# A change to a kernel

A Trainium2 kernel in raw Bass. Each change is traced through the code before it is run; then its result is given, and at the end why.

## The inputs

The reference program's inputs, by name, type and shape:

~~~text
L0_attn_x: float32 [4, 1024, 256]
L0_attn_conv_w: float32 [256, 1, 4]
L0_attn_conv_b: float32 [256]
L0_attn_Win: float32 [256, 80]
L0_attn_b_in: float32 [80]
L0_attn_Wout: float32 [16, 256]
L0_attn_b_out: float32 [256]
L0_attn_A_log: float32 [16]
L0_ffn_gate_w: float32 [8, 256]
L0_ffn_gate_b: float32 [8]
L0_ffn_w1: float32 [8, 256, 1024]
L0_ffn_b1: float32 [8, 1024]
L0_ffn_w2: float32 [8, 1024, 256]
L0_ffn_b2: float32 [8, 256]
L1_attn_a: float32 [64, 64]
L1_attn_b: float32 [64, 64]
L1_attn_c: float32 [64, 64]
L1_ffn_w_gate: float32 [704, 256]
L1_ffn_w_up: float32 [704, 256]
L1_ffn_w_down: float32 [256, 704]
~~~

## The kernel

This version passes the check below. Parts that the changes do not touch are left out, as marked.

~~~python
from contextlib import ExitStack
import concourse.bass as bass
from concourse import mybir
F32 = mybir.dt.float32
I32 = mybir.dt.int32
U32 = mybir.dt.uint32
ALU = mybir.AluOpType
ACT = mybir.ActivationFunctionType
AX_X = mybir.AxisListType.X
P = 128
B, L, D = 4, 1024, 256
TB = L // P
NT = B * TB
KT = D // P
LN_EPS = 1e-5
NS = 16
TAPS = 4
PROJ = 3 * NS
E = 8
H = 1024
HT = H // P
SLOT_TILES = 2 * NT + E - 1
TAB = SLOT_TILES + 2
DUMMY = NT * P
XRING = 6
# ... lines 26 to 34 stand in the diff
VROWS = P
VLAST = 511
# ... lines 37 to 39 left out
FI = 704
FB = 16
# ... lines 42 to 47 left out
def build(nc, x, conv_w, conv_b, Win, b_in, Wout, b_out, A_log, gate_w, gate_b, w1, b1, w2, b2,
          ka, kb, kc, w_gate, w_up, w_down, out):
    ctx = ExitStack()
    with ctx:
        def sb(name, shape, dt=F32):
# ... lines 53 to 59 stand in the diff
        t_rows = nc.dram_tensor("t_rows", [P, NK, P], F32, kind="Internal").ap()
        w_rows = nc.dram_tensor("w_rows", [NK, P, KD], F32, kind="Internal").ap()
# ... lines 62 to 69 stand in the diff
        O_AT = W1_CUR + RAW + 2 * PAIRS * KD
        assert VROWS * (KD + 1) <= RAW + 2 * PAIRS * KD
        W1 = sb("W1", [P, O_AT + PAIRS * P])
        W2 = sb("W2", [P, E * HT * D])
        R = sb("R", [P, R_SIZE])
        X = sb("X", [P, NT, D])
        ident = sb("ident", [P, P])
        iota = sb("iota", [P, P])
        mv = sb("mv", [P, NT, 2])
        ve = sb("ve", [P, NT])
        rstd = sb("rstd", [P, NT])
        minus = sb("minus", [P, NT])
        stats = sb("stats", [P, 4, 6])
        neghalf = sb("neghalf", [P, 4])
        kac = sb("kac", [P, 2, KD])
        kk = sb("kk", [P, P])
# ... lines 86 to 91 stand in the diff
        def carve(region, at, *shape):
            n = 1
            for s in shape:
                n *= s
            v = region[:, at[0]:at[0] + n]
            at[0] += n
            if len(shape) > 1:
                names = "abcdef"[:len(shape)]
                v = v.rearrange("p (" + " ".join(names) + ") -> p " + " ".join(names),
                                **dict(zip(names, shape)))
# ... lines 102 to 116 stand in the diff
        xc = carve(W2, at, 2, KT, L)
        proj = carve(W2, at, NT, PROJ)
        assert at[0] <= E * HT * D
        at = [0]
        s_na, s_e, s_l, s_dA, s_Ab, s_Q, s_t1, s_t2 = [carve(W2, at, NT, NS) for _ in range(8)]
        at = [0]
        scanA = carve(R, at, L)
        scanC = carve(R, at, L)
        winr = carve(R, at, KT, 5 * NS)
# ... lines 126 to 137 left out
        woR = carve(R, at, D)
        gwr = carve(R, at, D)
        gwT = carve(R, at, KT, E)
# ... lines 141 to 147 stand in the diff
        kanorm = carve(R, at, KD)
        kmask = carve(R, at, 1)
        zero_rows = carve(R, at, D)
        before = carve(R, at, P)
# ... lines 152 to 154 left out
        at = [shared]
        r_p, r_t, r_oh1, r_oh2, r_p2, r_M, r_exc, r_slot = [carve(R, at, NT * E) for _ in range(8)]
        r_red = carve(R, at, 4, NT)
        r_s = carve(R, at, 2, NT)
        r_hi = carve(R, at, 2, NT)
        r_lo = carve(R, at, 2, NT)
        r_gate = carve(R, at, 2, NT)
        r_first = carve(R, at, E)
        r_tok = carve(R, at, NT)
        r_reset = carve(R, at, E, NT)
# ... lines 165 to 179 stand in the diff
        assert at[0] <= W1_CUR
        at = [W1_CUR]
        vw = carve(W1, at, VROWS, KD + 1)
        at = [W1_CUR]
# ... lines 184 to 187 left out
        at = [W1_CUR]
# ... lines 189 to 204 left out
        at = [0]
# ... lines 206 to 209 left out
        psum = [ctx.enter_context(nc.psum_tensor(f"bank{k}", [P, 2, 512], F32)) for k in range(4)]
        w1_cur = [W1[:, k * KT * H:(k + 1) * KT * H].rearrange("p (k n) -> p k n", k=KT) for k in range(2)]
        def bank(k):
            return psum[k // 2][:, k % 2, :]
        S = {}
        def s(name):
            if name not in S:
                S[name] = sem(name)
            return S[name]
# ... lines 219 to 223 left out
        def _(sp):
            sp.dma_start(cw, conv_w.rearrange("(k p) o t -> p k (o t)", p=P)).then_inc(s("consts_in"), 16)
            sp.dma_start(cb, conv_b.rearrange("(k p) -> p k", p=P), allow_slow_non_contiguous=True).then_inc(s("consts_in"), 16)
            sp.dma_start(X[:, 0:4, :], x_tiles[:, 0:4, :]).then_inc(s("x_in0"), 16)
            for k in range(KT):
# ... lines 229 to 234 stand in the diff
                sp.dma_start(X[:, 4 * g:4 * g + 4, :], x_tiles[:, 4 * g:4 * g + 4, :]).then_inc(s(f"x_in{g}"), 16)
            sp.dma_start(vw[NK:P, 0, 1:], kb).then_inc(s("late_in"), 16)
# ... lines 237 to 243 stand in the diff
                sp.dma_start(woR[32 * b:32 * b + NS, :], Wout).then_inc(s("wo_in"), 16)
# ... lines 245 to 257 stand in the diff
            for g in range(NT // 4):
# ... lines 259 to 269 stand in the diff
                if not first:
                    sp.wait_ge(s("h_done"), 2 * t - 2)
                sp.dma_start(w1_cur[k], rows).then_inc(s(f"w1_in{k}"), 16)
            sp.wait_ge(s("experts_ready"), 1)
# ... lines 274 to 299 left out
            for t in range(2, SLOT_TILES):
# ... lines 301 to 304 left out
                if t == 20:
                    sp.wait_ge(s("v_step"), 2 * half)
                    store_w(half).then_inc(s("w_stored1"), 16)
                    sp.dma_start(v_rows[0], vw[0:NK, half:P, 1:]).then_inc(s("v_stored0"), 16)
                    sp.wait_ge(s("kk_done"), P // 8)
# ... lines 310 to 316 stand in the diff
                    turn_direct((t - 24) // 2)
# ... lines 318 to 323 left out
                if t == 31:
                    sp.wait_ge(s("v_step"), 4 * half)
                    sp.dma_start(v_rows[1], vw[0:NK, half:P, 1:]).then_inc(s("v_stored1"), 16)
                if 41 <= t < 45:
                    load_carry(0, (t - 41) // 2, (t - 41) % 2 * (PAIRS // 2))
                if t == 50:
                    sp.wait_ge(s("v_step"), 8 * half)
                    sp.dma_start(v_rows[2], vw[0:NK, half:P, 1:]).then_inc(s("v_stored2"), 16)
# ... lines 332 to 345 left out
            sp.wait_ge(s("h_done"), 2 * SLOT_TILES)
# ... lines 347 to 349 left out
            sp.wait_ge(s("scattered0"), 16 * (SLOT_TILES // 2 + 1))
            sp.wait_ge(s("scattered1"), 16 * (SLOT_TILES // 2))
            for g in range(NT // 4):
                sp.dma_start(X[:, 4 * g:4 * g + 4, :], x2_tiles[:, 4 * g:4 * g + 4, :]).then_inc(s(f"x_in{g}"), 16)
            for n in range(2, BATCHES):
                load_in(n)
            with sp.Fori(0, NT) as i:
                sp.wait_ge(s("rows_done"), i + 1)
                sp.dma_start(out_tiles[:, bass.ds(i, 1), :], X[:, bass.ds(i, 1), :]).then_inc(s("stored"), 16)
            sp.wait_ge(s("stored"), 16 * NT)
# ... lines 360 to 365 stand in the diff
            nc.gpsimd.memset(xT[:, :, :, L + 1:L + 4], 0.0).then_inc(s("padded"), 1)
            nc.gpsimd.memset(xc[:, :, :, L - 1:L], 0.0).then_inc(s("padded"), 1)
# ... lines 368 to 375 left out
            nc.gpsimd.memset(kones, 1.0).then_inc(s("pool_consts"), 1)
            nc.gpsimd.memset(vw[:, :, 0:1], 0.0).then_inc(s("pool_consts"), 1)
            nc.gpsimd.memset(woR, 0.0).then_inc(s("wo_zero"), 1)
            nc.gpsimd.memset(ABC.rearrange("p a b c d -> p (a b c d)"), 0.0).then_inc(s("pool_step"), 1)
            pool.wait_ge(s("pool_step"), 3)
            nc.gpsimd.memset(ABC[:, 1, :, :, NS:NS + 1], 1.0).then_inc(s("abc_ones"), 1)
            nc.gpsimd.memset(ABC[:, 2, :, :, NS:NS + 1], 1.0).then_inc(s("abc_ones"), 1)
            nc.gpsimd.memset(zero_rows, 0.0).then_inc(s("rows_zero"), 1)
# ... lines 384 to 403 left out
            nc.gpsimd.memset(r_reset[:, :, 0:1], 0.0).then_inc(s("route_consts"), 1)
            def gather(t, k, own):
                nc.gpsimd.tensor_copy(gather_ids[k][:, :], table_id[:, bass.ds(t, 1)]).then_inc(s("gather_copied"), 1)
                pool.wait_ge(s("gather_copied"), own)
                pool.sem_inc(s("pool_passed"), 1)
# ... lines 409 to 411 left out
            def scatter_rows(t, k):
                nc.gpsimd.tensor_copy(scatter_ids[k][:, :], table_id[:, bass.ds(t, 1)]).then_inc(s("scatter_copied"), 1)
                pool.wait_ge(s("scatter_copied"), t + 1)
            def scatter(t, k):
                pool.wait_ge(s("y_ready"), t + 1)
                pool.sem_inc(s("pool_passed"), 1)
                pool.indirect_dma_start(out=x2_rows, in_=y_out[k], in_offset=None, compute_op=ALU.add,
# ... lines 419 to 433 stand in the diff
            def hand_over(t, k, landed):
                pool.wait_ge(s(f"scattered{k}"), landed)
                pool.sem_inc(s("y_free"), 1)
# ... lines 437 to 449 left out
            pool.wait_ge(s(f"gathered{SLOT_TILES % XRING}"), 16 * (ROUNDS + 1))
# ... lines 451 to 454 left out
            def link(ins):
                steps["n"] += 1
                ins.then_inc(s("pool_link"), 1)
                pool.wait_ge(s("pool_link"), steps["base"] + steps["n"])
# ... lines 459 to 463 left out
                pool.sem_inc(s("pool_passed"), 1)
# ... lines 465 to 508 left out
        def _(act):
            for name in ACT_CREDITS:
                act.sem_inc(s(name), 1)
# ... lines 512 to 514 left out
            for b in range(B):
# ... lines 516 to 521 stand in the diff
                                   bank(jj % 2).rearrange("p (k n) -> p k n", k=KT)).then_inc(s("xT_ready"), 1)
                act.wait_ge(s("xT_ready"), (b + 1) * (TB // 2))
                if b >= 2:
                    act.wait_ge(s("proj_done"), b - 1)
# ... lines 526 to 531 stand in the diff
            nc.scalar.activation(s_l, s_e, ACT.Ln, bias=1.0).then_inc(s("soft_log"), 1)
            act.wait_ge(s("dA_ready"), 1)
            nc.scalar.activation(s_Ab, s_dA, ACT.Exp).then_inc(s("Abar_ready"), 1)
# ... lines 535 to 578 stand in the diff
                e = expert(t)
                act.wait_ge(s("y_done"), t + 1)
                for hb in range(2):
                    act.wait_ge(s("h_done"), 2 * t + hb + 1)
                    for q in range(4 * hb, 4 * hb + 4):
                        last = nc.scalar.activation(hT[k][:, q, :], bank(2 + 2 * k + hb)[:, P * (q % 4):P * (q % 4 + 1)],
                                                    ACT.Relu, bias=b1T[:, bass.ds(e * HT + q, 1)])
                    last.then_inc(s("hT_ready"), 1)
            def x_cols(t, k):
                act.wait_ge(s("xg_used"), t + 1)
# ... lines 589 to 614 stand in the diff
                    act.wait_ge(s("wq_transposed"), n + 1)
                    n += 1
                    nc.scalar.copy(wguT[m][:, k, :], psum[1 + (n - 1) % 3].rearrange("p a n -> p (a n)")[:, 0:FI]
                                   ).then_inc(s("wqT_ready"), 1)
            for k in range(KT):
# ... lines 620 to 623 left out
                nc.scalar.copy(wdnT[0:FLAST, FT - 1, k * P:(k + 1) * P], src[0:FLAST, FT - 1, :]).then_inc(s("wqT_ready"), 1)
            for g in range(NT // 4):
                ln_apply(g, "ln2_root", "x2_ready", 3)
            for n in range(BATCHES):
                for m in range(SHIFTS + 1):
                    act.wait_ge(s("state_done"), (SHIFTS + 1) * n + m + 1)
                    nc.scalar.copy(carried[m][n % 2].rearrange("p q b j c -> p (q b j c)"),
                                   bank(n % 2)[:, 0:QUAD * B * CARRY * CH]).then_inc(s("state_read"), 1)
# ... lines 632 to 681 left out
        @block.tensor
# ... lines 683 to 691 stand in the diff
                        pe.wait_ge(s(f"x_in{(b * TB + 2 * jj) // 4}"), 16)
                    n = b * (TB // 2) + jj
                    if n >= 2:
                        pe.wait_ge(s("xT_ready"), n - 1)
                    for k in range(KT):
                        for j in range(2):
                            last = nc.tensor.transpose(bank(jj % 2)[:, 256 * k + P * j:256 * k + P * j + P],
                                                       X[:, b * TB + 2 * jj + j, k * P:(k + 1) * P], ident[:, :])
                    last.then_inc(s("x_transposed"), 1)
            def project(b):
                pe.wait_ge(s("convolved"), b + 1)
                if b == 0:
                    pe.wait_ge(s("w48_ready"), 1)
                if b >= 2:
                    pe.wait_ge(s("proj_read"), b - 1)
                for j in range(TB):
                    for k in range(KT):
                        last = nc.tensor.matmul(bank(4 + b % 2)[:, PROJ * j:PROJ * (j + 1)],
# ... lines 710 to 725 stand in the diff
            for kind in range(3):
                for j in range(TB):
                    last = nc.tensor.transpose(bank(2 * kind + j // 4)[:, P * (j % 4):P * (j % 4) + P],
                                               ABC[:, kind, j, :, :].rearrange("p b n -> p (b n)"), ident[:, :])
# ... lines 730 to 736 stand in the diff
                for i in range(4 * g, 4 * g + 4):
                    b, j = i // TB, i % TB
                    last = nc.tensor.matmul(psum[g % 2][:, (i % 4) // 2, 256 * (i % 2):256 * (i % 2) + 256],
# ... lines 740 to 792 stand in the diff
                    last = nc.tensor.transpose(bank(0)[:, P * kt:P * kt + P], xg[k][:, P * kt:P * kt + P], ident[:, :])
# ... lines 794 to 814 left out
            def expert(t):
                return pe.value_load(tile_expert[0:1, bass.ds(t, 1)], min_val=0, max_val=E - 1)
# ... lines 817 to 988 left out
        def _(dve):
# ... lines 990 to 992 left out
            def link(ins):
                chain[0] += 1
                ins.then_inc(s(scope["sem"]), 1)
                dve.wait_ge(s(scope["sem"]), scope["base"] + chain[0])
# ... lines 997 to 999 left out
            V.tensor_copy(ksum[:, 3:4], ksum[:, 0:1]).then_inc(s("ksum_ready"), 1)
# ... lines 1001 to 1008 left out
            V.tensor_scalar(w48b[:, :, NS:], w48b[:, :, NS:], 0.5, None, ALU.mult).then_inc(s("w48_ready"), 1)
            link(V.reciprocal(ksum[:, 1:2], ksum[:, 0:1]))
            V.tensor_scalar(kanorm, kar, ksum[:, 1:2], None, ALU.mult)
# ... lines 1012 to 1018 stand in the diff
            dve.wait_ge(s("a_exp"), 1)
# ... lines 1020 to 1036 left out
                last.then_inc(s("convolved"), 1)
            def proj_out(b):
# ... lines 1039 to 1044 stand in the diff
                proj_out(b - 1)
            proj_out(B - 1)
            dve.wait_ge(s("proj_read"), B)
# ... lines 1048 to 1053 left out
            V.tensor_copy(perm(2), tiles(proj[:, :, 2 * NS:])).then_inc(s("abc_ready"), 1)
# ... lines 1055 to 1065 left out
            V.tensor_tensor(perm(1), tiles(s_Q), tiles(proj[:, :, NS:2 * NS]), ALU.mult).then_inc(s("abc_ready"), 1)
            dve.wait_ge(s("scanA_ready"), 2)
            dve.wait_ge(s("abc_transposed"), 4)
            link(V.tensor_tensor_scan(scanC, scanA, psum[1][:, :, :].rearrange("p a n -> p (a n)"), 0.0, ALU.mult, ALU.add))
            dve.wait_ge(s("abc_transposed"), 6)
# ... lines 1071 to 1079 stand in the diff
                link(last)
# ... lines 1081 to 1083 left out
                V.tensor_scalar(ve[:, 4 * g:4 * g + 4], mv[:, 4 * g:4 * g + 4, 1], LN_EPS, None, ALU.add).then_inc(s(done), 1)
# ... lines 1085 to 1091 left out
            for g in range(NT // 4):
                ln1_in(g)
# ... lines 1094 to 1109 stand in the diff
                link(V.tensor_tensor(te(r_t), te(src), bt(r_gate[:, c, :]), ALU.is_equal))
                link(V.tensor_tensor(te(r_t), te(r_t), be(r_first), ALU.mult))
# ... lines 1112 to 1116 left out
            V.tensor_tensor(r_M, r_oh1, r_oh2, ALU.add).then_inc(s("picked"), 1)
# ... lines 1118 to 1130 left out
            for c, hot in enumerate((r_oh1, r_oh2)):
                link(V.tensor_tensor(r_t, hot, r_slot, ALU.mult))
# ... lines 1133 to 1165 stand in the diff
                    dve.wait_ge(s("v_step"), r + 1)
# ... lines 1167 to 1174 left out
                    V.scalar_tensor_tensor(out=vw[:, then, 1:], in0=a_1, scalar=vw[:, now, KD:KD + 1],
                                           in1=vw[:, now, 0:KD], op0=ALU.mult, op1=ALU.add).then_inc(s("v_step"), 1)
            def taps(c):
                dve.wait_ge(s("v_step"), 8 * c + 8)
                link(V.tensor_tensor(kprod, vw[:, 8 * c:8 * c + 8, 1:], c_1.unsqueeze(1).broadcast_to([P, 8, KD]), ALU.mult))
                V.tensor_reduce(kk[:, 8 * c:8 * c + 8], kprod, AX_X, ALU.add).then_inc(s("kk_done"), 1)
            def y_bias(t, k, e):
                dve.wait_ge(s("y_done"), t + 3)
                dve.wait_ge(s("y_free"), t + 1)
# ... lines 1184 to 1190 stand in the diff
                blocks = lambda v: v.rearrange("p (b f) -> p b f", f=FB)
                each = lambda v: v[0:n, 0:nb].unsqueeze(2).broadcast_to([n, nb, FB])
# ... lines 1193 to 1201 left out
                link(V.tensor_tensor(ww, ww, mm, ALU.add))
                link(V.tensor_tensor(ww, ww, mm, ALU.subtract))
# ... lines 1204 to 1210 stand in the diff
                    taps(t)
                elif t < 48:
# ... lines 1213 to 1374 left out
~~~

## The check

Each version is built for the chip and then run in the instruction-level simulator with its race detector on. The run must end, and the outputs must be finite and agree with the reference within bounds. A version can fail by a data race, a semaphore race, a deadlock, NaN or inf, wrong values, a read of memory that it has not written, or a refusal by the build. The simulator fills memory that was never written with NaN and refuses most reads of bytes that still belong to an earlier tile.

## Change 1, to the kernel above

~~~diff
--- before.py
+++ after.py
@@ -26,9 +26,8 @@
 ROUNDS = SLOT_TILES // XRING
 NK, KD = 64, 64
 CH = D // NK
-UNITS = 2 * NT
-LO_BUFS = 32
-LO_OF = ("pool", "act", "dve", "dve", "pool", "act", "dve", "dve")
+HOT = 8
+HOT_POOL = 6
 PAIRS = NK // 2
 QUAD = 4
 BATCHES = PAIRS // QUAD
@@ -53,7 +52,7 @@
             return ctx.enter_context(nc.sbuf_tensor(name, shape, dt))
         def sem(name):
             return ctx.enter_context(nc.semaphore(name))
-        x1_rows = nc.dram_tensor("x1_rows", [DUMMY + P, D + E], F32, kind="Internal").ap()
+        x1_rows = nc.dram_tensor("x1_rows", [DUMMY + P, D], F32, kind="Internal").ap()
         x2_rows = nc.dram_tensor("x2_rows", [DUMMY + P, D], F32, kind="Internal").ap()
         k_rows = nc.dram_tensor("k_rows", [NK, 2 * P], F32, kind="Internal").ap()
         o_rows = nc.dram_tensor("o_rows", [NK, KD + P], F32, kind="Internal").ap()
@@ -62,8 +61,7 @@
         v_rows = nc.dram_tensor("v_rows", [SHIFTS, NK, KD, KD], F32, kind="Internal").ap()
         x_tiles = x.rearrange("b (j p) d -> p (b j) d", p=P)
         out_tiles = out.rearrange("b (j p) d -> p (b j) d", p=P)
-        x1_tiles = x1_rows[0:DUMMY, 0:D].rearrange("(i p) d -> p i d", p=P)
-        p1_tiles = x1_rows[0:DUMMY, D:D + E].rearrange("(i p) d -> p i d", p=P)
+        x1_tiles = x1_rows[0:DUMMY, :].rearrange("(i p) d -> p i d", p=P)
         x2_tiles = x2_rows[0:DUMMY, :].rearrange("(i p) d -> p i d", p=P)
         W1_CUR = 2 * KT * H
         RAW = 2 * FT * D + KT * FI
@@ -86,6 +84,7 @@
         V_first = sb("V_first", [P, PAIRS, KD])
         b1T = sb("b1T", [P, E * HT])
         table_id = sb("table_id", [P, TAB], I32)
+        table_gate = sb("table_gate", [P, TAB])
         tile_expert = sb("tile_expert", [1, TAB], I32)
         gather_ids = [sb(f"gather_ids{s}", [P, 1], I32) for s in range(XRING)]
         scatter_ids = [sb(f"scatter_ids{s}", [P, 1], I32) for s in range(2)]
@@ -102,15 +101,15 @@
             return v
         at = [0]
         Xf = X[:, :, :].rearrange("p i d -> p (i d)")
-        xg = [carve(Xf, at, D + E) for _ in range(XRING)]
+        xg = [carve(Xf, at, D) for _ in range(XRING)]
         xgT = [carve(Xf, at, KT, P) for _ in range(2)]
         hT = [carve(Xf, at, HT, P) for _ in range(2)]
         y_out = [carve(Xf, at, D) for _ in range(2)]
         B2 = carve(Xf, at, E * D)
         wq_w, wq_m = carve(Xf, at, FI), carve(Xf, at, FI)
         kprod = carve(Xf, [at[0] - 2 * FI], 8, KD)
-        wq_max = carve(Xf, at, FI // FB)
-        wq_scale, wq_inv = [kk[:, k * (FI // FB):(k + 1) * (FI // FB)] for k in range(2)]
+        wq_max, wq_scale = [carve(Xf, at, FI // FB) for _ in range(2)]
+        wq_inv = kk[:, 0:FI // FB]
         assert at[0] <= NT * D
         at = [0]
         xT = carve(W2, at, 2, KT, L + 4)
@@ -141,7 +140,8 @@
         gbr = carve(R, at, E)
         b1r = carve(R, at, P)
         x1T = carve(R, at, 4, KT, P)
-        lgT = [scanA[:, 0:4 * P], scanA[:, 4 * P:]]
+        woT = scanA[:, 0:KT * P].rearrange("p (k n) -> p k n", k=KT)
+        woG, gsum = winr[:, 0, 0:E], winr[:, 1, 0:E]
         kar = carve(R, at, KD)
         ksum = carve(R, at, 8)
         kones = carve(R, at, P)
@@ -165,15 +165,15 @@
         r_ones = carve(R, at, P)
         r_e = carve(R, at, 4, E)
         r_dummy = carve(R, at, 1)
-        r_nlo = carve(R, at, 2, NT)
+        lo_cols = carve(R, at, 2, HOT // 2)
         r_tf = carve(R, at, 2, TAB)
         r_tx = carve(R, at, 2, TAB)
         assert at[0] <= R_SIZE, at[0]
+        at = [0]
+        hot_hi = [carve(R, at, 2, TAB) for _ in range(HOT)]
+        assert at[0] <= 2 * L
         x1T_flat = x1T.rearrange("p i k n -> p (i k n)")
-        hi_homes = ((V_first[:, :, :].rearrange("p h n -> p (h n)"), 28), (R[:, 0:2 * L], 28), (x1T_flat, 8))
-        hot_hi = [home[:, TAB * m:TAB * (m + 1)] for home, n in hi_homes for m in range(n)]
-        assert len(hot_hi) == UNITS
-        hot_lo = [W1[:, O_AT + P * m:O_AT + P * (m + 1)] for m in range(LO_BUFS)]
+        hot_lo = [x1T_flat[:, m * P:(m + 1) * P] for m in range(HOT)]
         T0 = R[:, 0:NK * P].rearrange("p (h n) -> p h n", h=NK)
         at = [0]
         G = carve(W1, at, NK, KD)
@@ -229,6 +229,7 @@
                 sp.dma_start(winr[:, k, :], Win[k * P:(k + 1) * P, :]).then_inc(s("consts_in"), 16)
             sp.dma_start(binr, b_in.rearrange("(a n) -> a n", a=1).broadcast_to([P, 5 * NS])).then_inc(s("consts_in"), 16)
             sp.dma_start(alog, A_log.rearrange("(a n) -> a n", a=1).broadcast_to([P, NS])).then_inc(s("consts_in"), 16)
+            sp.dma_start(gwr[0:E, :], gate_w).then_inc(s("gw_in"), 16)
             for k in range(2):
                 sp.dma_start(kar[k * NK:(k + 1) * NK, :], ka).then_inc(s("consts_in"), 16)
             for g in range(1, NT // 4):
@@ -237,7 +238,6 @@
             for k in range(2):
                 sp.dma_start(kac[k * NK:(k + 1) * NK, 1, :], kc).then_inc(s("late_in"), 16)
             sp.dma_start(gbr, gate_b.rearrange("(a n) -> a n", a=1).broadcast_to([P, E])).then_inc(s("late_in"), 16)
-            sp.dma_start(gwr[0:E, :], gate_w).then_inc(s("late_in"), 16)
             sp.dma_start(b1r[0:E * HT, :], b1.rearrange("e (q p) -> (e q) p", p=P)).then_inc(s("late_in"), 16)
             sp.wait_ge(s("wo_zero"), 1)
             for b in range(B):
@@ -245,13 +245,13 @@
                 sp.dma_start(woR[32 * b + NS:32 * b + NS + 1, :],
                              b_out.rearrange("(a n) -> a n", a=1)).then_inc(s("wo_in"), 16)
             sp.wait_ge(s("rows_zero"), 1)
-            sp.dma_start(x1_rows[DUMMY:DUMMY + P, 0:D], zero_rows).then_inc(s("x1_stored"), 16)
-            sp.dma_start(x1_rows[DUMMY:DUMMY + P, D:D + E], zero_rows[:, 0:E]).then_inc(s("x1_stored"), 16)
+            sp.dma_start(x1_rows[DUMMY:DUMMY + P, :], zero_rows).then_inc(s("x1_stored"), 16)
             sp.dma_start(x2_rows[DUMMY:DUMMY + P, :], zero_rows).then_inc(s("x1_stored"), 16)
             sp.dma_start(k_rows[:, 0:P], zero_rows[0:NK, 0:P]).then_inc(s("k_stored"), 16)
-            sp.wait_ge(s("late_in"), 16 * 6)
+            sp.wait_ge(s("late_in"), 16 * 5)
             sp.dma_start(o_rows[:, 0:KD], kac[0:NK, 1, :]).then_inc(s("k_stored"), 16)
             sp.wait_ge(s("abc_ready"), 3)
+            sp.wait_ge(s("logits_x"), B)
             for e in range(E):
                 sp.dma_start(W2[:, e * HT * D:(e + 1) * HT * D].rearrange("p (k n) -> p k n", k=HT),
                              w2[e].rearrange("(k p) n -> p k n", p=P)).then_inc(s("w2_in"), 16)
@@ -259,11 +259,8 @@
                 sp.wait_ge(s("x1_ready"), g + 1)
                 sp.dma_start(x1_tiles[:, 4 * g:4 * g + 4, :], X[:, 4 * g:4 * g + 4, :]).then_inc(s("x1_stored"), 16)
                 sp.dma_start(x2_tiles[:, 4 * g:4 * g + 4, :], X[:, 4 * g:4 * g + 4, :]).then_inc(s("x1_stored"), 16)
-            sp.wait_ge(s("x1_stored"), 16 * (3 + 2 * (NT // 4)))
-            sp.wait_ge(s("x1_transposed"), NT // 4)
+            sp.wait_ge(s("x1_stored"), 16 * (2 + 2 * (NT // 4)))
             sp.dma_start(B2, b2.rearrange("(a e) n -> a (e n)", a=1).broadcast_to([P, E * D])).then_inc(s("b2_in"), 16)
-            sp.wait_ge(s("probs_ready"), 1)
-            sp.dma_start(p1_tiles, r_p.rearrange("p (t e) -> p t e", e=E), allow_slow_non_contiguous=True).then_inc(s("p1_stored"), 16)
             def expert_up(t, k, first=False):
                 e = sp.value_load(tile_expert[0:1, bass.ds(t, 1)], min_val=0, max_val=E - 1)
                 rows = w1[bass.ds(e, 1)].rearrange("a (k p) n -> p (a k) n", p=P)
@@ -310,7 +307,6 @@
                     sp.dma_start(k_rows[:, P:2 * P], kk[NK:P, :]).then_inc(s("k_stored"), 16)
                     sp.dma_start(o_rows[:, KD:KD + P], kk[0:NK, :]).then_inc(s("k_stored"), 16)
                 if t == 24:
-                    sp.wait_ge(s("p1_stored"), 16)
                     sp.wait_ge(s("k_stored"), 16 * 4)
                     sp.wait_ge(s("v_stored0"), 16)
                 if 24 <= t < 40 and t % 2 == 0:
@@ -360,6 +356,7 @@
         @block.gpsimd
         def _(pool):
             pool.sem_inc(s("y_free"), 2)
+            pool.sem_inc(s("hot_lo_ready"), 1)
             nc.gpsimd.memset(ident[:, :], 0.0).then_inc(s("pool_step"), 1)
             nc.gpsimd.memset(before, 1.0).then_inc(s("pool_step"), 1)
             nc.gpsimd.memset(xT[:, :, :, 0:1], 0.0).then_inc(s("padded"), 1)
@@ -419,15 +416,17 @@
                                         out_offset=bass.IndirectOffsetOnAxis(ap=scatter_ids[k][:, :].bitcast(U32), axis=0)
                                         ).then_inc(s(f"scattered{k}"), 16)
             pool.wait_ge(s("places_ready"), 1)
-            for u in range(UNITS):
-                if LO_OF[u % 8] == "pool":
-                    if u >= LO_BUFS:
-                        pool.wait_ge(s("hot_used"), u - LO_BUFS + 1)
-                    nc.gpsimd.tensor_scalar(hot_lo[u % LO_BUFS], iota[:, :], r_lo[:, u % 2, u // 2:u // 2 + 1], None,
-                                            ALU.is_equal).then_inc(s("pool_lo"), 1)
+            with pool.Fori(0, NT - HOT // 2 + 1, HOT // 2) as i2:
+                pool.wait_ge(s("hot_lo_ready"), HOT_POOL * i2 + 1)
+                nc.gpsimd.tensor_copy(lo_cols, r_lo[:, :, bass.ds(i2, HOT // 2)]).then_inc(s("lo_copied"), HOT // 2)
+                pool.wait_ge(s("lo_copied"), i2 + HOT // 2)
+                for m in range(HOT_POOL):
+                    pool.wait_ge(s("hot_used"), 2 * i2 + (m + 1))
+                    pool.sem_inc(s("pool_passed"), 1)
+                    nc.gpsimd.tensor_scalar(hot_lo[m], iota[:, :], lo_cols[:, m % 2, m // 2:m // 2 + 1], None,
+                                            ALU.is_equal).then_inc(s("hot_lo_ready"), HOT // 2)
             pool.wait_ge(s("table_ready"), 1)
-            pool.wait_ge(s("x1_stored"), 16 * (3 + 2 * (NT // 4)))
-            pool.wait_ge(s("p1_stored"), 16)
+            pool.wait_ge(s("x1_stored"), 16 * (2 + 2 * (NT // 4)))
             for q in range(XRING):
                 gather(q, q, q + 1)
             scatter_rows(0, 0)
@@ -516,6 +515,7 @@
                 m = b % 2
                 if b >= 2:
                     act.wait_ge(s("convolved"), b - 1)
+                    act.wait_ge(s("logits_x"), b - 1)
                 for jj in range(TB // 2):
                     act.wait_ge(s("x_transposed"), b * (TB // 2) + jj + 1)
                     nc.scalar.copy(xT[:, m, :, 1 + 256 * jj:257 + 256 * jj],
@@ -526,6 +526,8 @@
                 for k in range(KT):
                     nc.scalar.activation(xc[:, m, k, 0:L - 1], xT[:, m, k, 0:L - 1], ACT.Identity, bias=cb[:, k:k + 1],
                                          scale=cw[:, k, 0:1]).then_inc(s("first_tap"), 1)
+            act.wait_ge(s("wo_turned"), 1)
+            nc.scalar.copy(woT.rearrange("p k n -> p (k n)"), bank(3)[:, 0:KT * P]).then_inc(s("woT_ready"), 1)
             act.wait_ge(s("soft_arg"), 1)
             nc.scalar.activation(s_e, s_na, ACT.Exp).then_inc(s("act_step"), 1)
             act.wait_ge(s("act_step"), 1)
@@ -535,44 +537,16 @@
             for k in range(2):
                 act.wait_ge(s("abc_transposed"), k + 1)
                 nc.scalar.copy(scanA[:, 512 * k:512 * k + 512], bank(k)).then_inc(s("scanA_ready"), 1)
-            def logits_out(g):
-                act.wait_ge(s("logits_turned"), g + 1)
-                if g >= 2:
-                    act.wait_ge(s("logits_done"), g - 1)
-                nc.scalar.copy(lgT[g % 2][0:E, :], bank(7)[0:E, :]).then_inc(s("lgT_ready"), 1)
             def ln_apply(g, root, done, n=4):
                 act.wait_ge(s(root), g + 1)
                 for j in range(4 * g, 4 * g + n):
                     last = nc.scalar.activation(X[:, j, :], X[:, j, :], ACT.Identity, bias=minus[:, j:j + 1],
                                                 scale=rstd[:, j:j + 1])
                 last.then_inc(s(done), 1)
-            def x1_out(g):
-                act.wait_ge(s("x1_transposed"), g + 1)
-                if g:
-                    act.wait_ge(s("logits_turned"), g)
-                nc.scalar.copy(x1T.rearrange("p i k n -> p (i k n)"),
-                               psum[2][:, :, :].rearrange("p a n -> p (a n)")).then_inc(s("x1T_ready"), 1)
-            for g in range(NT // 4 + 2):
-                if g < NT // 4:
-                    ln_apply(g, "ln1_root", "x1_ready")
-                if g >= 1 and g < NT // 4 + 1:
-                    x1_out(g - 1)
-                if g >= 2:
-                    logits_out(g - 2)
+            for g in range(NT // 4):
+                ln_apply(g, "ln1_root", "x1_ready")
             act.wait_ge(s("centered"), 1)
             nc.scalar.activation(r_t, r_p, ACT.Exp).then_inc(s("route_exp"), 1)
-            act.wait_ge(s("places_ready"), 1)
-            acts = [u for u in range(UNITS) if LO_OF[u % 8] == "act"]
-            for n, u in enumerate(acts):
-                if u >= LO_BUFS:
-                    act.wait_ge(s("hot_used"), u - LO_BUFS + 1)
-                nc.scalar.activation(hot_lo[u % LO_BUFS], iota[:, :], ACT.Square,
-                                     bias=r_nlo[:, u % 2, u // 2:u // 2 + 1]).then_inc(s("act_square"), 1)
-                if n % 2 == 1:
-                    act.wait_ge(s("act_square"), n + 1)
-                    for v in acts[n - 1:n + 1]:
-                        nc.scalar.activation(hot_lo[v % LO_BUFS], hot_lo[v % LO_BUFS], ACT.Relu, bias=1.0,
-                                             scale=-1.0).then_inc(s("act_lo"), 1)
             def expert(t):
                 return act.value_load(tile_expert[0:1, bass.ds(t, 1)], min_val=0, max_val=E - 1)
             def relu(t, k):
@@ -589,26 +563,20 @@
                 if not isinstance(t, int) or t > 1:
                     act.wait_ge(s("h_done"), 2 * t - 2)
                 nc.scalar.copy(xgT[k].rearrange("p k n -> p (k n)"), bank(0)[:, 0:D]).then_inc(s("xgT_ready"), 1)
-            def scale(t, q):
-                e = expert(t)
+            def scale(t, k):
                 act.wait_ge(s("y_biased"), t + 2)
-                nc.scalar.activation(y_out[q % 2], y_out[q % 2], ACT.Copy,
-                                     scale=xg[q][:, bass.ds(D + e, 1)]).then_inc(s("y_ready"), 1)
+                nc.scalar.activation(y_out[k], y_out[k], ACT.Copy,
+                                     scale=table_gate[:, bass.ds(t, 1)]).then_inc(s("y_ready"), 1)
             act.wait_ge(s("table_ready"), 1)
             x_cols(0, 0)
             x_cols(1, 1)
             relu(0, 0)
-            with act.Fori(0, ROUNDS) as i:
-                for q in range(XRING):
-                    t = i * XRING + q
-                    relu(t + 1, 1 - q % 2)
-                    x_cols(t + 2, q % 2)
-                    scale(t, q)
-            for t in range(ROUNDS * XRING, SLOT_TILES):
-                if t + 1 < SLOT_TILES:
-                    relu(t + 1, 1 - t % 2)
-                    x_cols(t + 2, t % 2)
-                scale(t, t % XRING)
+            with act.Fori(0, SLOT_TILES - 2, 2) as t2:
+                for k in range(2):
+                    relu(t2 + k + 1, 1 - k)
+                    x_cols(t2 + k + 2, k)
+                    scale(t2 + k, k)
+            scale(SLOT_TILES - 1, 0)
             n = 0
             for m in range(2):
                 for k in range(KT):
@@ -683,9 +651,10 @@
         def _(pe):
             for name in PE_CREDITS:
                 pe.sem_inc(s(name), 1)
+            pe.sem_inc(s("hot_used"), HOT)
             pe.wait_ge(s("pool_consts"), 6)
             pe.wait_ge(s("ksum_ready"), 1)
-            nc.tensor.matmul(bank(6)[:, 0:1], kones[0:NK, :], ksum[0:NK, 3:4], start=True, stop=True).then_inc(s("kmean_done"), 1)
+            nc.tensor.matmul(bank(2)[:, 0:1], kones[0:NK, :], ksum[0:NK, 3:4], start=True, stop=True).then_inc(s("kmean_done"), 1)
             def x_turned(b):
                 for jj in range(TB // 2):
                     if jj % 2 == 0:
@@ -710,16 +679,47 @@
                                                 xc[:, b % 2, k, P * j:P * (j + 1)], w48b[:, k, :],
                                                 start=(k == 0), stop=(k == KT - 1))
                 last.then_inc(s("proj_done"), 1)
+            def gate_turned():
+                pe.wait_ge(s("gw_in"), 16)
+                for k in range(KT):
+                    last = nc.tensor.transpose(bank(7)[:, P + k * E:P + (k + 1) * E], gwr[0:E, k * P:(k + 1) * P], ident[0:E, 0:E])
+                last.then_inc(s("gwT_done"), 1)
+            def logits_in(b):
+                pe.wait_ge(s("xT_ready"), (b + 1) * (TB // 2))
+                pe.wait_ge(s("gwT_ready"), 1)
+                for j in range(TB):
+                    i = b * TB + j
+                    for k in range(KT):
+                        last = nc.tensor.matmul(bank(6)[:, E * i:E * (i + 1)], xT[:, b % 2, k, 1 + P * j:1 + P * (j + 1)],
+                                                gwT[:, k, :], start=(i == 0 and k == 0), stop=False, skip_group_check=True)
+                last.then_inc(s("logits_x"), 1)
+            def out_turned():
+                pe.wait_ge(s("wo_in"), 16 * 2 * B)
+                for k in range(KT):
+                    last = nc.tensor.transpose(bank(3)[:, k * P:(k + 1) * P], woR[:, k * P:(k + 1) * P], ident[:, :])
+                last.then_inc(s("wo_turned"), 1)
             x_turned(0)
-            for b in range(1, B):
-                x_turned(b)
-                project(b - 1)
-            project(B - 1)
-            pe.wait_ge(s("late_in"), 16 * 6)
-            for k in range(KT):
-                last = nc.tensor.transpose(bank(6)[:, k * E:(k + 1) * E], gwr[0:E, k * P:(k + 1) * P], ident[0:E, 0:E])
-            last = nc.tensor.transpose(bank(7)[:, 0:E * HT], b1r[0:E * HT, :], ident[0:E * HT, 0:E * HT])
-            last.then_inc(s("gwT_done"), 1)
+            gate_turned()
+            x_turned(1)
+            logits_in(0)
+            project(0)
+            logits_in(1)
+            x_turned(2)
+            project(1)
+            x_turned(3)
+            out_turned()
+            logits_in(2)
+            project(2)
+            logits_in(3)
+            project(3)
+            pe.wait_ge(s("late_in"), 16 * 5)
+            nc.tensor.transpose(bank(7)[:, 0:E * HT], b1r[0:E * HT, :], ident[0:E * HT, 0:E * HT])
+            pe.wait_ge(s("woT_ready"), 1)
+            for at_, left in ((E * HT, woT), (E * HT + E, None)):
+                for k in range(KT):
+                    last = nc.tensor.matmul(bank(7)[:, at_:at_ + E], kones if left is None else left[:, k, :], gwT[:, k, :],
+                                            start=(k == 0), stop=(k == KT - 1), skip_group_check=True)
+            last.then_inc(s("woG_done"), 1)
             pe.wait_ge(s("abc_ones"), 2)
             pe.wait_ge(s("abc_ready"), 3)
             pe.wait_ge(s("proj_read"), B)
@@ -730,7 +730,6 @@
                     if j % 4 == 3:
                         last.then_inc(s("abc_transposed"), 1)
             pe.wait_ge(s("scanC_ready"), 2)
-            pe.wait_ge(s("wo_in"), 16 * 2 * B)
             def out_rows(g):
                 if g >= 2:
                     pe.wait_ge(s("y1_read"), g - 1)
@@ -740,53 +739,28 @@
                                             scanC[32 * b:32 * b + NS + 1, P * j:P * (j + 1)],
                                             woR[32 * b:32 * b + NS + 1, :], start=True, stop=True)
                 last.then_inc(s("y1_done"), 1)
-            def gate_rows(g):
-                pe.wait_ge(s("x1_ready"), g + 1)
-                if g:
-                    pe.wait_ge(s("x1T_ready"), g)
-                for i in range(4):
-                    for k in range(KT):
-                        last = nc.tensor.transpose(psum[2][:, i // 2, 256 * (i % 2) + P * k:256 * (i % 2) + P * k + P],
-                                                   X[:, 4 * g + i, P * k:P * (k + 1)], ident[:, :])
-                last.then_inc(s("x1_transposed"), 1)
             def logits(g):
-                pe.wait_ge(s("x1T_ready"), g + 1)
-                if g:
-                    pe.wait_ge(s("lgT_ready"), g)
-                for k in range(KT):
-                    last = nc.tensor.matmul(bank(7)[0:E, :].rearrange("p (i n) -> p i n", i=4), gwT[:, k, :],
-                                            x1T[:, :, k, :], start=(k == 0), stop=(k == KT - 1))
-                last.then_inc(s("logits_turned"), 1)
-            def logits_back(g):
-                pe.wait_ge(s("lgT_ready"), g + 1)
-                for i in range(4):
-                    last = nc.tensor.transpose(bank(6)[:, E * (4 * g + i):E * (4 * g + i + 1)],
-                                               lgT[g % 2][0:E, P * i:P * (i + 1)], ident[0:E, 0:E])
+                for i in range(4 * g, 4 * g + 4):
+                    b, j = i // TB, i % TB
+                    last = nc.tensor.matmul(bank(6)[:, E * i:E * (i + 1)], scanC[32 * b:32 * b + NS + 1, P * j:P * (j + 1)],
+                                            woG[32 * b:32 * b + NS + 1, :], start=False, stop=True, skip_group_check=True)
                 last.then_inc(s("logits_done"), 1)
-            pe.wait_ge(s("gwT_ready"), 1)
-            for g in range(NT // 4 + 4):
-                if g < NT // 4:
-                    out_rows(g)
-                if 2 <= g < NT // 4 + 2:
-                    gate_rows(g - 2)
-                if 3 <= g < NT // 4 + 3:
-                    logits(g - 3)
-                if g >= 4:
-                    logits_back(g - 4)
+            out_rows(0)
+            pe.wait_ge(s("woG_ready"), 1)
+            for g in range(NT // 4):
+                if g + 1 < NT // 4:
+                    out_rows(g + 1)
+                logits(g)
             pe.wait_ge(s("picked"), 1)
             nc.tensor.matmul(bank(0)[:, 0:NT * E], before, r_M, start=True, stop=True).then_inc(s("ranks_done"), 1)
             nc.tensor.matmul(bank(1)[:, 0:NT * E], r_ones, r_M, start=True, stop=True).then_inc(s("ranks_done"), 1)
-            count = {"pool": 0, "act": 0, "dve": 0}
-            for u in range(UNITS):
-                lo = LO_OF[u % 8]
-                count[lo] += 1
-                if lo == "pool":
-                    pe.wait_ge(s("pool_lo"), count[lo])
-                elif lo == "act":
-                    pe.wait_ge(s("act_lo"), count[lo])
-                pe.wait_ge(s("hot_ready"), u + 1)
-                nc.tensor.matmul(bank(2)[:, 0:TAB], hot_lo[u % LO_BUFS], hot_hi[u], start=(u == 0), stop=(u == UNITS - 1)
-                                 ).then_inc(s("hot_used"), 1)
+            with pe.Fori(0, NT - HOT // 2 + 1, HOT // 2) as i2:
+                for c in range(HOT):
+                    if c < HOT_POOL:
+                        pe.wait_ge(s("hot_lo_ready"), HOT_POOL * i2 + (HOT // 2 * (c + 1) + 1))
+                    pe.wait_ge(s("hot_ready"), 2 * i2 + (c + 1))
+                    nc.tensor.matmul(bank(2)[:, 0:2 * TAB], hot_lo[c], hot_hi[c].rearrange("p a n -> p (a n)"),
+                                     start=False, stop=False, skip_group_check=True).then_inc(s("hot_used"), 1)
             def x_rows(t, k, m):
                 pe.wait_ge(s(f"gathered{k}"), m * 16)
                 for kt in range(KT):
@@ -1012,7 +986,7 @@
             a_1, c_1 = kac[:, 0, :], kac[:, 1, :]
             link(V.tensor_copy(a_1, kar))
             dve.wait_ge(s("kmean_done"), 1)
-            link(V.tensor_scalar(kmask.bitcast(I32), bank(6)[:, 0:1], 1.0 / NK, 1e-4, ALU.mult, ALU.is_gt))
+            link(V.tensor_scalar(kmask.bitcast(I32), bank(2)[:, 0:1], 1.0 / NK, 1e-4, ALU.mult, ALU.is_gt))
             link(V.copy_predicated(a_1, kmask.bitcast(I32).broadcast_to([P, KD]), kanorm))
             link(V.tensor_copy(vw[0:NK, 0, 1:], kac[0:NK, 0, :]))
             dve.wait_ge(s("pool_consts"), 6)
@@ -1039,6 +1013,8 @@
                 dve.wait_ge(s("proj_done"), b + 1)
                 V.tensor_tensor(proj[:, b * TB:(b + 1) * TB, :], bank(4 + b % 2)[:, 0:TB * PROJ].rearrange("p (j n) -> p j n", n=PROJ),
                                 bin48.unsqueeze(1).broadcast_to([P, TB, PROJ]), ALU.add).then_inc(s("proj_read"), 1)
+            dve.wait_ge(s("gwT_done"), 1)
+            V.tensor_copy(gwT.rearrange("p k n -> p (k n)"), bank(7)[:, P:P + KT * E]).then_inc(s("gwT_ready"), 1)
             convolve(0)
             for b in range(1, B):
                 convolve(b)
@@ -1071,9 +1047,10 @@
             for k in range(2):
                 V.tensor_tensor(scanC[:, 512 * k:512 * k + 512], scanC[:, 512 * k:512 * k + 512], bank(4 + k),
                                 ALU.mult).then_inc(s("scanC_ready"), 1)
-            dve.wait_ge(s("gwT_done"), 1)
+            dve.wait_ge(s("woG_done"), 1)
             V.tensor_copy(b1T[:, :], bank(7)[:, 0:E * HT])
-            V.tensor_copy(gwT.rearrange("p k n -> p (k n)"), bank(6)[:, 0:KT * E]).then_inc(s("gwT_ready"), 1)
+            V.tensor_copy(woG, bank(7)[:, E * HT:E * HT + E])
+            V.tensor_copy(gsum, bank(7)[:, E * HT + E:E * HT + 2 * E]).then_inc(s("woG_ready"), 1)
             def ln_var(g, done):
                 for j in range(4):
                     last = V.bn_stats(stats[:, j, :], X[:, 4 * g + j, :])
@@ -1094,16 +1071,20 @@
             te = lambda v: v.rearrange("p (t e) -> p t e", e=E)
             bt = lambda v: v.unsqueeze(2).broadcast_to([P, NT, E])
             be = lambda v: v.unsqueeze(1).broadcast_to([P, NT, E])
+            dve.wait_ge(s("ln1_root"), NT // 4)
+            dve.wait_ge(s("late_in"), 16 * 5)
+            dve.wait_ge(s("route_consts"), 5)
+            link(V.tensor_tensor(te(r_t), be(gsum), bt(minus[:, :]), ALU.mult))
+            V.tensor_tensor(te(r_t), te(r_t), be(gbr), ALU.add)
             dve.wait_ge(s("logits_done"), NT // 4)
-            dve.wait_ge(s("route_consts"), 5)
-            link(V.tensor_tensor(te(r_p), te(bank(6)[:, 0:NT * E]), be(gbr), ALU.add))
+            link(V.tensor_tensor(te(r_p), te(bank(6)[:, 0:NT * E]), bt(rstd[:, :]), ALU.mult))
+            link(V.tensor_tensor(r_p, r_p, r_t, ALU.add))
             link(V.tensor_reduce(r_red[:, 0, :], te(r_p), AX_X, ALU.max))
             V.tensor_tensor(te(r_p), te(r_p), bt(r_red[:, 0, :]), ALU.subtract).then_inc(s("centered"), 1)
             dve.wait_ge(s("route_exp"), 1)
             link(V.tensor_reduce(r_red[:, 1, :], te(r_t), AX_X, ALU.add))
             link(V.reciprocal(r_red[:, 1, :], r_red[:, 1, :]))
-            V.tensor_tensor(te(r_p), te(r_t), bt(r_red[:, 1, :]), ALU.mult).then_inc(s("probs_ready"), 1)
-            dve.wait_ge(s("probs_ready"), 1)
+            link(V.tensor_tensor(te(r_p), te(r_t), bt(r_red[:, 1, :]), ALU.mult))
             src = r_p
             for c, hot in enumerate((r_oh1, r_oh2)):
                 link(V.tensor_reduce(r_gate[:, c, :], te(src), AX_X, ALU.max))
@@ -1133,33 +1114,30 @@
                 link(V.tensor_reduce(r_s[:, c, :], te(r_t), AX_X, ALU.add))
             link(V.tensor_scalar(r_hi, r_s, 1.0 / P, -(P - 1.0) / (2 * P), ALU.mult, ALU.add))
             link(V.tensor_scalar(r_hi, r_hi, RINT, RINT, ALU.add, ALU.subtract))
-            V.scalar_tensor_tensor(out=r_lo, in0=r_hi, scalar=-float(P), in1=r_s, op0=ALU.mult, op1=ALU.add)
-            V.scalar_tensor_tensor(out=r_nlo, in0=r_hi, scalar=float(P), in1=r_s, op0=ALU.mult, op1=ALU.subtract
+            V.scalar_tensor_tensor(out=r_lo, in0=r_hi, scalar=-float(P), in1=r_s, op0=ALU.mult, op1=ALU.add
                                    ).then_inc(s("places_ready"), 1)
-            dve.wait_ge(s("places_ready"), 1)
-            def expert_of(e):
-                dve.wait_ge(s("expert_step"), e)
-                if e == 0:
-                    V.tensor_scalar(r_tx[:, 0, :], iota[:, 0:TAB], r_e[:, 1, 0:1], None, ALU.is_ge).then_inc(s("expert_step"), 1)
-                elif e < E - 1:
-                    V.scalar_tensor_tensor(out=r_tx[:, e % 2, :], in0=iota[:, 0:TAB], scalar=r_e[:, 1, e:e + 1],
-                                           in1=r_tx[:, 1 - e % 2, :], op0=ALU.is_ge, op1=ALU.add).then_inc(s("expert_step"), 1)
-                else:
-                    V.tensor_copy(tile_expert[:, :], r_tx[0:1, (E - 2) % 2, :]).then_inc(s("experts_ready"), 1)
-            for u in range(UNITS):
-                i, c = u // 2, u % 2
-                if LO_OF[u % 8] == "dve":
-                    if u >= LO_BUFS:
-                        dve.wait_ge(s("hot_used"), u - LO_BUFS + 1)
-                    V.tensor_scalar(hot_lo[u % LO_BUFS], iota[:, :], r_lo[:, c, i:i + 1], None, ALU.is_equal)
-                V.tensor_scalar(hot_hi[u], iota[:, 0:TAB], r_hi[:, c, i:i + 1], r_tok[:, i:i + 1],
-                                ALU.is_equal, ALU.mult).then_inc(s("hot_ready"), 1)
-                if 4 <= u < 4 + E:
-                    expert_of(u - 4)
-            dve.wait_ge(s("hot_used"), UNITS)
-            tab = bank(2)[:, 0:TAB]
-            link(V.tensor_scalar(r_tf[:, 1, :], tab, 0.0, r_dummy, ALU.is_equal, ALU.mult))
-            link(V.scalar_tensor_tensor(out=r_tf[:, 0, :], in0=tab, scalar=-1.0, in1=r_tf[:, 1, :], op0=ALU.add, op1=ALU.add))
+            link(V.tensor_scalar(r_tx[:, 0, :], iota[:, 0:TAB], r_e[:, 1, 0:1], None, ALU.is_ge))
+            for e in range(1, E - 1):
+                link(V.scalar_tensor_tensor(out=r_tx[:, e % 2, :], in0=iota[:, 0:TAB], scalar=r_e[:, 1, e:e + 1],
+                                            in1=r_tx[:, 1 - e % 2, :], op0=ALU.is_ge, op1=ALU.add))
+            V.tensor_copy(tile_expert[:, :], r_tx[0:1, (E - 2) % 2, :]).then_inc(s("experts_ready"), 1)
+            link(V.memset(bank(2)[:, 0:2 * TAB], 0.0))
+            with dve.Fori(0, NT - HOT // 2 + 1, HOT // 2) as i2:
+                for m in range(HOT):
+                    i, c = i2 + m // 2, m % 2
+                    dve.wait_ge(s("hot_used"), 2 * i2 + (m + 1))
+                    if m >= HOT_POOL:
+                        V.tensor_scalar(hot_lo[m], iota[:, :], r_lo[:, c, bass.ds(i, 1)], None, ALU.is_equal)
+                    V.tensor_scalar(hot_hi[m][:, 0, :], iota[:, 0:TAB], r_hi[:, c, bass.ds(i, 1)],
+                                    r_tok[:, bass.ds(i, 1)], ALU.is_equal, ALU.mult)
+                    V.tensor_scalar(hot_hi[m][:, 1, :], iota[:, 0:TAB], r_hi[:, c, bass.ds(i, 1)],
+                                    r_gate[:, c, bass.ds(i, 1)], ALU.is_equal, ALU.mult).then_inc(s("hot_ready"), 1)
+            dve.wait_ge(s("hot_used"), 2 * NT + HOT)
+            tab = bank(2)[:, 0:2 * TAB].rearrange("p (a n) -> p a n", a=2)
+            V.tensor_copy(table_gate[:, :], tab[:, 1, :])
+            link(V.tensor_copy(r_tf[:, 0, :], tab[:, 0, :]))
+            link(V.tensor_scalar(r_tf[:, 1, :], r_tf[:, 0, :], 0.0, r_dummy, ALU.is_equal, ALU.mult))
+            link(V.scalar_tensor_tensor(out=r_tf[:, 0, :], in0=r_tf[:, 0, :], scalar=-1.0, in1=r_tf[:, 1, :], op0=ALU.add, op1=ALU.add))
             V.tensor_copy(table_id[:, :], r_tf[:, 0, :]).then_inc(s("table_ready"), 1)
             def v_steps(lo, hi):
                 for r in range(lo, min(hi, VLAST)):
@@ -1184,7 +1162,7 @@
                 V.tensor_tensor(y_out[k], bank(6)[:, 0:D], B2[:, bass.ds(e * D, D)], ALU.add).then_inc(s("y_biased"), 1)
             def expert(t):
                 return dve.value_load(tile_expert[0:1, bass.ds(t, 1)], min_val=0, max_val=E - 1)
-            dve.wait_ge(s("x1_stored"), 16 * (3 + 2 * (NT // 4)))
+            dve.wait_ge(s("x1_stored"), 16 * (2 + 2 * (NT // 4)))
             dve.wait_ge(s("b2_in"), 16)
             def quantize(dst, src, n, w):
                 nb = w // FB
@@ -1204,7 +1182,7 @@
                 return V.tensor_tensor(blocks(dst), blocks(ww), each(q_scale), ALU.mult)
             prep = [(wgu[m][0:(P if r < FT - 1 else FLAST), r, :], P if r < FT - 1 else FLAST, D)
                     for m in range(2) for r in range(FT)] + [(wdn[:, k, FHALF * a:FHALF * (a + 1)], P, FHALF) for k in range(KT) for a in range(2)]
-            dve.wait_ge(s("late_in"), 16 * 6)
+            dve.wait_ge(s("late_in"), 16 * 5)
             for t in range(SLOT_TILES):
                 if t < 16:
                     v_steps(8 * t, 8 * t + 8)
~~~

### Trace

1. The diff, in order.
- Constants: UNITS, LO_BUFS and LO_OF go; HOT = 8 and HOT_POOL = 6 come.
- DRAM: x1_rows narrows to D columns and p1_tiles goes.
- SBUF: table_gate is added; xg is D wide; wq_scale moves into X; woT lies over scanA; woG and gsum lie over winr; lo_cols replaces r_nlo; hot_hi sits in R[0:2L] and hot_lo in x1T.
- SP: gwr gets gw_in; late_in falls to 5; x1_stored falls to 2+16; the W2 load waits for logits_x; p1 traffic goes.
- Pool: a credit on hot_lo_ready, and a loop for hot_lo.
- ACT: a logits_x wait, the woT copy, no x1T or lgT copies, no hot_lo share, scale by table_gate in a Fori.
- PE: kmean in bank 2, gate and out transposes in banks 7 and 3, logits in bank 6, a looped table matmul in bank 2.
- DVE: gwT is read early, woG and gsum are copied, logits use rstd and minus, and the table loop runs with a PSUM memset.

2. Sizes. SLOT_TILES = 2*32+7 = 71 and TAB = 73. hot_hi takes 8*2*73 = 1168 columns, below 2L = 2048. hot_lo takes 8*128 = 1024, exactly x1T's 4*2*128. In X the carves run 6*256 = 1536, 2048, 4096, 4608, 6656, 8064, then 88 more give 8152 of 8192. kprod starts at 8064-1408 = 6656, over wq_w as before. R loses 64 columns and gains 8.

3. DMA counts. late_in: kb 1, kc 2, gbr 1, b1r 1 make 5, matching 16*5. x1_stored: two zero-row stores and 2*8 tile stores make 18, matching 16*(2+8*2). gw_in is one DMA, and `pe.wait_ge(s("gw_in"), 16)` matches.

4. Can the front part deadlock? PE runs x_turned(0), gate_turned, x_turned(1), logits_in(0), project(0), logits_in(1), x_turned(2). DVE blocks on gwT_done before convolve(0); PE reaches gate_turned needing, once `pool_consts` and `ksum_ready` are met, only ACT copies of batch 0 and the DMAs. ACT at b=2 needs convolved 1 and logits_x 1; logits_in(0) precedes x_turned(2). At b=3 it needs logits_x 2, and logits_in(1) also precedes x_turned(2). Inside x_turned(2), n=10 needs xT_ready 9, ACT's first copy of b=2, which is free by then. x_turned(3) at n=14 needs xT_ready 13, so convolved 2 and ACT's b=2 taps, which need proj_done 1; all lie earlier. out_turned waits wo_in, which rests on wo_zero alone. project(2) needs proj_read 1, from proj_out(0). No cycle.

5. Is xT still alive when s_na and its neighbours overwrite W2 from column 0? Their DVE writes follow `dve.wait_ge(s("proj_read"), B)`, hence proj_done 4, signalled by project(3), after logits_in(3) on PE. MATMULs complete in program order, so the reads are over. The W2 load also has `logits_x` >= B.

6. Bank 6 bits. Only i=0, k=0 has start=True; it clears the whole bank. Each other tile's k=0 meets clear bits and overwrites, k=1 adds, and the later scanC*woG matmul adds again. Does something clear bank 6 between? The ABC transposes use banks 0 to 5, out_rows uses psum[0] and psum[1], woG uses bank 7, and kmean has moved to bank 2. The bits survive.

7. Bank 7. gwT columns 128..143 are copied before gwT_ready, which logits_in waits for, so the later b1r transpose does not meet the read. The woG group at 64..71 is finished before gsum's start=True at 72..79 clears bits; data stays. DVE reads after woG_done. For bank 3, PE waits woT_ready before reusing it, and scanA is rewritten only after abc_transposed, which follows the woG matmuls.

8. Algebra. X after LN is (x+y)*rstd + minus, with minus = -mean*rstd. Logits become rstd*(x·g + scanC·woR·g) + minus*gsum + gbr. woT holds woR by d, giving woG rows at 32*b..32*b+16, including b_out at row 16 beside the ones row. kones times gwT gives column sums. The formula agrees.

9. woG and gsum in winr: winr is last read for w48b, on DVE, before these copies. A clash with r_* is only conceivable if shared covers winr; the line that sets it is left out. Even at shared = 2L, r_t starts 256 columns on, past winr's 160, and r_p is written only after logits_done and after gsum's read. The second r_t add has no link, but the next linked DVE instruction completes after it before r_t is read.

10. Row tiles: logits at b=0 and b=1 write bank 6 from different row groups, and the skill page on PSUM warns of two such writes at once. Between logits(1) and logits(2) stand four out_rows(3) matmuls of 256 columns in another bank, and MATMULs finish in order, so the small b=0 writes are complete before the b=1 ones begin.

11. Table loop, i2 = 0,4,...,28, eight trips.
- hot_used starts at 8. DVE trip 0, m=0 waits 1; trip i2=4, m=0 waits 9, after the first matmul; i2=28, m=7 waits 64, which is unit 55 done, the last user of slot 7. The end wait is 64+8 = 72.
- hot_ready: PE waits 2*i2+c+1, from 1 to 64.
- hot_lo_ready starts at 1, six increments of 4 make 24 = 6*4 per trip. PE trip 0, c=0 waits 5, c=5 waits 25; at i2=28, c=5 waits 168+25 = 193, the total 1+8*24. Pool waits 25 before the second lo_cols copy, so no scalar is overwritten in use.
- lo_copied: 4 per trip against i2+4.
Slots 6 and 7 have hot_lo written by DVE before the hot_ready increment. The credits come from the same sequencers as their later increments, so no wait is met by the wrong one.

12. The table matmuls never use start. `link(V.memset(bank(2)[:, 0:2 * TAB], 0.0))` covers all 146 columns. The skill page on PSUM says zero is right whether a bit is set or clear on trn2. The memset is complete before the first hot_ready. DVE's last earlier read of bank 2 is its own y1 read, and the PE writes there precede it. The output of 146 columns fits one bank.

13. Does r_gate equal the former gate? It is the maximum of r_p, then of the second source, while the former path read r_p at the tile's expert: equal for both choices, by the is_equal match. A later rewrite in lines left out cannot be seen. Empty slots get gate 0 and the dummy row. table_gate is copied before table_ready on the same engine.

14. ACT loop: Fori(0,69,2) gives t2 = 0..68, t up to 69; relu reaches 70, x_cols 71, then scale(70,0). The former tail did the same calls. Parity 1-k matches t+1. Scale no longer reads xg, so a gather only has fewer readers to respect.

15. Operands: the DVE scalars at `bass.ds(i, 1)` are [P,1] fp32 in SBUF, both of one dtype; Pool uses the static lo_cols. Pool touches no PSUM. The experts chain ends at r_tx index 0, (E-2)%2, with every step linked.

16. Weighing: no counter, bank or lifetime is broken. The riskiest new access is the unstarted accumulation in bank 2, closed by the linked memset; next is bank 6, closed by its single start. What remains is aliasing in lines left out and the builder's view of register-offset scalars. The forecast is a pass.

Verdict before the run: it passes the check (chance of passing: 80 in 100).

### Result

The version failed with a data race.

~~~text
PsumBankConflict: PSUM bank conflict (core 0): PE WRITE(bank3) and the earlier PE WRITE(bank3) both use PSUM bank 6, partitions 0-31, and nothing orders them: the earlier instruction is PE instruction #246 and engine PE is only synchronized with PE instructions through #234. PSUM collision: two Tensor Engine matmuls from different row tiles (stationary operands at SBUF partitions 0 and 32, tiling mode 32x128) write the same PSUM bank quadrant (partitions 0-127 and 0-127) without ordering. The PE array runs different row tiles of one tiling mode concurrently; on trn2 this is NRT error 1004 (PSUM_COLLISION) at 4 or more fp32 columns per matmul and silently wrong sums at 1-2 columns.
Prior Instruction I-2986 :  PE Matmult out=[dt.float32@bank3_set+56:[[1024, 128], [1, 8]]] in=[dt.float32@R_set+2048:[[8320, 17], [1, 8]], dt.float32@R_set+1920:[[8320, 17], [1, 128]]] start_tensor_calc=False stop_tensor_calc=True tile_size=(32, 128) tile_position=(0, 0)  update:S[logits_done]++1
Current Instruction I-2992 :  PE Matmult out=[dt.float32@bank3_set+64:[[1024, 128], [1, 8]]] in=[dt.float32@R_set+268288:[[8320, 17], [1, 8]], dt.float32@R_set+267264:[[8320, 17], [1, 128]]] start_tensor_calc=False stop_tensor_calc=True tile_size=(32, 128) tile_position=(32, 0) 
~~~

## Trying a fix

Offset 56 in bank 6 is E*7, tile i = 7 with b = 0, the last matmul of `logits(1)`, PE #246. The current instruction writes offset 64, i = 8 with b = 1, the first of `logits(2)`. Its operands start at partition 32, since 32*8320+1024 = 267264, so the row tile changes from 0 to 32. The only newer wait, `y1_read` 2 in `out_rows(3)`, covers PE through `out_rows(1)`, which is #234. Step 10 saw the pair but trusted in-order finishing; different row tiles may run together. The change's new `logits` brings this about. The repair needs a wait on completion before each change of row tile, also at i = 16 and 24. `logits_done` already counts the finished groups, so `logits` can wait on it. `out_rows` keeps one row tile per group and reuses its banks behind `y1_read`.

~~~diff
--- before.py
+++ after.py
@@ -741,4 +741,6 @@
                 last.then_inc(s("y1_done"), 1)
             def logits(g):
+                if g:
+                    pe.wait_ge(s("logits_done"), g)
                 for i in range(4 * g, 4 * g + 4):
                     b, j = i // TB, i % TB
~~~

Before group g, PE waits for g completions of its own earlier groups, so every write of bank 6 from one row tile has landed before the next row tile starts. The increments precede the waits in program order and rest on nothing later, so no deadlock arises, and DVE's wait for 8 is unchanged. The first bank 6 writes use all 128 rows. What remains is a fault hidden behind this one, in the table loop or in left-out aliasing. Chance of passing: 80 in 100.

The patched version passed the check.

The run confirms that the wait orders the groups' bank 6 writes, the boundaries at i = 16 and 24 included; the patched version was not run on a chip. It cures the fault with more order than needed: `if g:` also waits before groups 1, 3, 5 and 7, where b does not change. Nothing of the change is undone, and no other printed place needs mending.

## Why change 1 failed

The rule comes from the message and the PSUM page: different row tiles of one tiling mode must not write one bank quadrant unordered, and software has to supply the order. The kernel before the change wrote the bank 6 logits by transposes of `lgT[g % 2][0:E, ...]`, all from partition 0, so those writes used a single row tile.

Harm on a chip is unclear for this pair. The message names error 1004 at 4 or more columns, and each matmul has 8. The TensorE page has MATMULs start and end in program order, and four 256-column matmuls on row tile 32 stand between.

The trace in hindsight. Step 10 reached the exact pair and closed it wrongly: "MATMULs finish in order, so the small b=0 writes are complete before the b=1 ones begin". In-order completion says that the earlier matmul ends no later than the later one, not that it ends before the later one begins. The TensorE page shows different row tiles overlapping with starts about 4 ns apart while completion stays in order. The intervening `out_rows(3)` matmuls may separate the two in time, but they are no semaphore edge.

Listing PE's waits between the two groups, and what each one proves finished, would have shown the gap. Step 10 also looked at one boundary of three. Step 16 repeated the error with "no counter, bank or lifetime is broken".

Recounted, the sizes in step 2, the DMA counts in step 3 and the semaphore values in step 11 hold.

To carry over. When a change makes matmuls from different row tiles of one tiling mode (stationary operands starting at partition 32 * b here) write one quadrant of a PSUM bank, look at each switch of row tile for a semaphore wait or an explicit drain that proves the earlier tile's last write there complete; in-order completion and intervening matmuls such as `out_rows(3)` here are not such an ordering.
